# A change to a kernel

A Trainium2 kernel in Tile. Each change is traced through the code before it is run; then its result is given, and at the end why.

## The inputs

From the reference program:

~~~python
kernel_name = 'mk_hybrid_d1_jaxref_r8_02cb15'
~~~

The reference program's inputs, by name, type and shape:

~~~text
L0_attn_a_x: float32 [2, 1024, 256]
L0_attn_a_w_qkv: float32 [256, 288]
L0_attn_a_b_qkv: float32 [288]
L0_attn_a_w_fc: float32 [256, 256]
L0_attn_a_b_fc: float32 [256]
L0_attn_b_Wq: float32 [256, 256]
L0_attn_b_Wk: float32 [256, 256]
L0_attn_b_Wv: float32 [256, 256]
L0_attn_b_Wo: float32 [256, 256]
L0_ffn_w12: float32 [8, 256, 256]
L0_ffn_w3: float32 [8, 256, 128]
L0_ffn_router_w: float32 [8, 256]
L0_ffn_expert_bias: float32 [8]
L0_ffn_sw1: float32 [1024, 256]
L0_ffn_sw2: float32 [1024, 256]
L0_ffn_sw3: float32 [256, 1024]
~~~

## The kernel

This version passes the check below.

~~~python
from collections import deque
from contextlib import ExitStack
from functools import partial
import numpy as np
import concourse.bass as bass
import concourse.tile as tile
from concourse import mybir
from concourse.masks import make_identity
from concourse._compat import with_exitstack
F32 = mybir.dt.float32
I32 = mybir.dt.int32
AF = mybir.ActivationFunctionType
ALU = mybir.AluOpType
AX = mybir.AxisListType
P = 128
BATCH, SEQ, E = 2, 1024, 256
H, D = 16, 16
NG = 4
TB = 512
NTB = BATCH * SEQ // TB
NX, HS, HR = 8, 1024, 128
NS = HS // 128
NT = 2 * SEQ // 128 + NX - 1
EC = E // P
NEG = -1e30
R_SHIFT, R_LO, R_HI = 16, 17, 18
ENGINES = {
    mybir.EngineType.PE,
    mybir.EngineType.DVE,
    mybir.EngineType.Activation,
    mybir.EngineType.Pool,
    mybir.EngineType.SP,
}
SLOPES = [0.5 ** (h * 8.0 / H) for h in range(1, H + 1)]
@with_exitstack
def tile_block(ctx: ExitStack, tc: tile.TileContext, a: dict, out: bass.AP):
    nc = tc.nc
    const = ctx.enter_context(tc.tile_pool(name="const", bufs=1))
    lnp = ctx.enter_context(tc.tile_pool(name="ln", bufs=3))
    ap = ctx.enter_context(tc.tile_pool(name="attn", bufs=2))
    dp = ctx.enter_context(tc.tile_pool(name="attn_dr", bufs=2, space=bass.MemoryType.DRAM))
    fp = ctx.enter_context(tc.tile_pool(name="ffn", bufs=2))
    pool = ctx.enter_context(tc.tile_pool(name="psum", bufs=1, space=bass.MemoryType.PSUM))
    xs = []
    for tb in range(NTB):
        t = const.tile([P, TB // P, E], F32, tag=f"x{tb}", name=f"x{tb}")
        nc.sync.dma_start(t, a["x"][tb * TB : (tb + 1) * TB, :].rearrange("(t p) d -> p t d", p=P))
        xs.append(t)
    def load(name, shape, src, eng):
        t = const.tile(shape, F32, tag=name, name=name)
        eng.dma_start(t, src)
        return t
    def rows(ap):
        return ap.rearrange("(c p) n -> p c n", p=P)
    def attention_weights(s, eng):
        w = {}
        for n in ("wk", "wv"):
            src = a[f"{s}_{n}"]
            w[n] = load(f"{s}_{n}", [P, src.shape[0] // P, src.shape[1]], rows(src), eng)
        w["bias"] = load(f"{s}_bias", list(a[f"{s}_bias"].shape), a[f"{s}_bias"], eng)
        return w
    def load_over(w, n, eng):
        src = a[f"{'ab'[w]}_{n}"]
        t = const.tile([P, src.shape[0] // P, src.shape[1]], F32, tag=n, name=f"{'ab'[w]}_{n}")
        eng.dma_start(t, rows(src))
        ws[w][n] = t
    ws = [attention_weights("a", nc.scalar), None]
    load_over(0, "wq", nc.scalar)
    load_over(0, "wo", nc.scalar)
    bv = load("a_bv", [P, D], a["a_bv"].partition_broadcast(P), nc.scalar)
    bo = load("a_bo", [P, E], a["a_bo"].partition_broadcast(P), nc.scalar)
    nc.vector.tensor_scalar(ws[0]["bias"][:, 0:NG], ws[0]["bias"][:, 0:NG], D**-0.5, None, ALU.mult)
    w_r = load("router", [P, EC, NX], rows(a["router"]), nc.gpsimd)
    e_bias = load("ebias", [P, NX], a["ebias"].partition_broadcast(P), nc.gpsimd)
    w_3 = load("w3", [P, NS, E], a["w3"], nc.gpsimd)
    ws[1] = attention_weights("b", nc.gpsimd)
    ident = const.tile([P, P], F32, tag="ident", name="ident")
    make_identity(nc, ident)
    hidden_keys = const.tile([P, TB], F32, tag="hidden", name="hidden")
    nc.gpsimd.memset(hidden_keys, 0.0)
    nc.gpsimd.affine_select(
        out=hidden_keys[:, TB - P : TB],
        in_=hidden_keys[:, TB - P : TB],
        compare_op=ALU.is_ge,
        fill=NEG,
        base=0,
        pattern=[[-1, P]],
        channel_multiplier=1,
    )
    later_keys = const.tile([P, P], F32, tag="later", name="later")
    nc.gpsimd.memset(later_keys, 0.0)
    nc.gpsimd.affine_select(
        out=later_keys,
        in_=later_keys,
        compare_op=ALU.is_ge,
        fill=NEG,
        base=0,
        pattern=[[1, P]],
        channel_multiplier=-1,
    )
    lower = const.tile([P, NX, NX], F32, tag="lower", name="lower")
    nc.gpsimd.memset(lower, 1.0)
    nc.gpsimd.affine_select(
        out=lower, in_=lower, compare_op=ALU.is_gt, fill=0.0, base=0, pattern=[[1, NX], [-1, NX]], channel_multiplier=0
    )
    before = const.tile([P, P], F32, tag="before", name="before")
    nc.gpsimd.memset(before, 1.0)
    nc.gpsimd.affine_select(
        out=before, in_=before, compare_op=ALU.is_gt, fill=0.0, base=0, pattern=[[1, P]], channel_multiplier=-1
    )
    ones = const.tile([P, P], F32, tag="ones", name="ones")
    nc.gpsimd.memset(ones, 1.0)
    tile_at = const.tile([P, NT], F32, tag="tile_at", name="tile_at")
    nc.gpsimd.iota(tile_at, pattern=[[1, NT]], base=0, channel_multiplier=0, allow_small_or_imprecise_dtypes=True)
    row_at = const.tile([P, 1], F32, tag="row_at", name="row_at")
    nc.gpsimd.iota(row_at, pattern=[[0, 1]], base=0, channel_multiplier=1, allow_small_or_imprecise_dtypes=True)
    sorted_x = [dp.tile([NT * P, E], F32, tag=f"sx{i}", name=f"sx{i}", bufs=1) for i in range(2)]
    sorted_y = [dp.tile([NT * P, E], F32, tag=f"sy{i}", name=f"sy{i}", bufs=1) for i in range(2)]
    zeros = hidden_keys[:, 0:E]
    for t in sorted_x:
        nc.gpsimd.dma_start(t.rearrange("(j p) d -> p j d", p=P), zeros.unsqueeze(1).broadcast_to([P, NT, E]))
    nc.gpsimd.tensor_scalar(w_3, w_3, 0.5, None, ALU.mult)
    ps = [pool.tile([P, 2, 512], F32, tag=f"ps{i}", name=f"ps{i}") for i in range(4)]
    pairs, halves = deque(range(4)), []
    def one():
        if not halves:
            n, _ = two()
            halves.extend([(n, 0), (n, 1)])
        n, j = halves.pop(0)
        return (n, j), ps[n][:, j, :]
    def free_one(at):
        halves.insert(0, at)
        n = at[0]
        if (n, 0) in halves and (n, 1) in halves:
            halves.remove((n, 0))
            halves.remove((n, 1))
            pairs.append(n)
    turns_of = [0] * 4
    def two():
        n = pairs.popleft()
        turns_of[n] += 1
        return n, ps[n]
    def alone(at, ins):
        n, j = at
        own = ins.ins.engine
        key = f"bank{n}_{turns_of[n]}_"
        tc.add_to_no_dep_group(f"{key}{j}_{own}", ins.ins)
        for e in (mybir.EngineType.PE, mybir.EngineType.DVE, mybir.EngineType.Activation):
            if e != own:
                tc.declare_no_dep(ins.ins, group=f"{key}{1 - j}_{e}", reason="another bank of the pair")
    vector = deque()
    queue = deque()
    fill = deque()
    moves = deque()
    later = []
    def after(steps, f):
        later.append([steps, f])
    def chain(*steps):
        def run(i):
            steps[i][1]()
            if i + 1 < len(steps):
                steps[i + 1][0].append(partial(run, i + 1))
        steps[0][0].append(partial(run, 0))
    def layernorm_pieces(s, tb, xh):
        x = xs[tb]
        nt = TB // P
        st = lnp.tile([P, nt, 6], F32, tag="st", name=f"st{s}_{tb}")
        mv = lnp.tile([P, nt, 2], F32, tag="mv", name=f"mv{s}_{tb}")
        rstd = lnp.tile([P, nt], F32, tag="rstd", name=f"rstd{s}_{tb}")
        def stats(t):
            nc.vector.bn_stats(st[:, t, :], x[:, t, :])
            nc.vector.bn_aggr(mv[:, t, :], st[:, t, :])
        ve = lnp.tile([P, nt], F32, tag="ve", name=f"ve{s}_{tb}")
        tmp = lnp.tile([P, nt], F32, tag="tmp", name=f"tmp{s}_{tb}")
        def guess():
            nc.vector.tensor_scalar(ve, mv[:, :, 1], 1e-5, None, ALU.add)
            nc.vector.tensor_scalar(rstd.bitcast(I32), ve.bitcast(I32), 1, None, ALU.arith_shift_right)
            nc.vector.tensor_scalar(
                rstd.bitcast(I32), rstd.bitcast(I32), -1.0, float(0x5F3759DF), ALU.mult, ALU.add
            )
        def newton():
            nc.vector.scalar_tensor_tensor(tmp, ve, -0.5, rstd, ALU.mult, ALU.mult)
            nc.vector.tensor_tensor(tmp, tmp, rstd, ALU.mult)
            nc.vector.scalar_tensor_tensor(rstd, tmp, 1.5, rstd, ALU.add, ALU.mult)
        def apply(t):
            h = lnp.tile([P, E], F32, tag=f"xh{s % 2}", name=f"xh{s}_{tb}_{t}", bufs=8 if s % 2 else 4)
            nc.vector.tensor_scalar(
                h, x[:, t, :], mv[:, t, 0:1], rstd[:, t : t + 1], ALU.subtract, ALU.mult
            )
            xh.append(h)
        return [partial(stats, t) for t in range(nt)] + [guess, newton, newton, newton] + [partial(apply, t) for t in range(nt)]
    xts, xhs, turning = {}, {}, []
    def turn(s, tb, c, xh):
        if c == 0:
            xts[s, tb] = lnp.tile([P, EC, TB], F32, tag=f"xt{s % 2}", name=f"xt{s}_{tb}", bufs=1 + s % 2)
        xt = xts[s, tb]
        n, pt = one()
        for t in range(TB // P):
            alone(n, nc.tensor.transpose(pt[:, t * P : (t + 1) * P], xh[t][:, c * P : (c + 1) * P], ident))
        if c == 0:
            alone(n, nc.vector.tensor_copy(xt[:, c, :], pt))
        else:
            alone(n, nc.scalar.copy(xt[:, c, :], pt))
        free_one(n)
    def normalize(s, tb, then):
        xh = xhs[s, tb] = []
        def turns():
            todo = [partial(turn, s, tb, c, xh) for c in range(EC)] + [then]
            if s % 2:
                queue.extend(todo)
            else:
                turning.append(((s // 2, tb, 0), todo))
        vector.extend(layernorm_pieces(s, tb, xh) + [turns])
    LAG = 10
    units = [(w, tb, g4) for w in range(2) for tb in range(NTB) for g4 in range(NG)]
    qs, ks, vs, maxima = {}, {}, {}, {}
    def multi_query(w):
        return w == 0
    def key_tile(w, tb, g4):
        return ks[w, tb, 0 if multi_query(w) else g4]
    def queries(w, tb, g4):
        n, pq = one()
        for c in range(EC):
            alone(n, nc.tensor.matmul(
                pq,
                ws[w]["wq"][:, c, g4 * P : (g4 + 1) * P],
                xts[2 * w, tb][:, c, :],
                start=(c == 0),
                stop=(c == EC - 1),
            ))
        at = g4 if multi_query(w) else g4 * 2 + tb % 2
        q = ap.tile([P, TB], F32, tag="q", name=f"q{w}{tb}{g4}", bufs=5)
        qs[w, tb, g4] = q
        alone(n, nc.scalar.activation(q, pq, AF.Identity, bias=ws[w]["bias"][:, at : at + 1], scale=D**-0.5))
        free_one(n)
    def keys(w, tb, g4):
        n, pk = one()
        for c in range(EC):
            alone(n, nc.tensor.matmul(
                pk,
                ws[w]["wk"][:, c, g4 * P : (g4 + 1) * P],
                xts[2 * w, tb][:, c, :],
                start=(c == 0),
                stop=(c == EC - 1),
            ))
        k = ap.tile([P, TB], F32, tag="k", name=f"k{w}{tb}{g4}", bufs=9)
        ks[w, tb, g4] = k
        nb = ws[w]["bias"].shape[1]
        alone(n, nc.scalar.activation(k, pk, AF.Identity, bias=ws[w]["bias"][:, nb - 1 : nb]))
        free_one(n)
        if not multi_query(w):
            cols = slice(tb % 2 * TB, (tb % 2 + 1) * TB)
            for j, r in enumerate((R_LO, R_HI)):
                nc.gpsimd.dma_start(k[r:P:32, :], a["ramp"][j, cols].partition_broadcast(4))
    def values(w, tb, k0, vb, nh):
        nk = TB // P
        if k0 == 0:
            v = ap.tile([P, nk, nh, D + 1], F32, tag=f"v{w}", name=f"v{w}{tb}", bufs=3)
            nc.gpsimd.memset(v[:, :, :, D : D + 1], 1.0)
            vs[w, tb] = v
        v = vs[w, tb]
        n, pv = one()
        pv = pv[:, 0 : vb * nh * D].rearrange("p (k h d) -> p k h d", k=vb, d=D)
        for i in range(vb):
            kt = k0 + i
            for c in range(EC):
                alone(n, nc.tensor.matmul(
                    pv[:, i, :, :],
                    xts[2 * w, tb][:, c, kt * P : (kt + 1) * P],
                    ws[w]["wv"][:, c, :],
                    start=(c == 0),
                    stop=(c == EC - 1),
                ))
        if multi_query(w):
            alone(n, nc.vector.tensor_tensor(
                v[:, :, 0, 0:D], pv[:, :, 0, :], bv.unsqueeze(1).broadcast_to([P, nk, D]), ALU.add
            ))
        else:
            alone(n, nc.vector.tensor_copy(v[:, k0 : k0 + vb, :, 0:D], pv))
        free_one(n)
    def pieces(w, tb, g4):
        r = [partial(queries, w, tb, g4)]
        if not multi_query(w) or g4 == 0:
            r.append(partial(keys, w, tb, g4))
        if g4 == 0:
            nh = 1 if multi_query(w) else H
            vb = min(TB // P, TB // (nh * D))
            r += [partial(values, w, tb, k0, vb, nh) for k0 in range(0, TB // P, vb)]
        return r
    def heads(pr, lhs, l0, rhs, c0, c1):
        ns, pair = two()
        for j in range(2):
            r = slice((2 * pr + j) * 32, (2 * pr + j + 1) * 32)
            nc.tensor.matmul(pair[:, j, c0:c1], lhs[r, l0 : l0 + P], rhs[r, c0:c1], start=True, stop=True)
        return ns, pair
    def max_scores(n, t, ck, pr):
        w, tb, g4 = units[n]
        if t == ck == pr == 0:
            maxima[n] = (
                ap.tile([P, NG, TB // P], F32, tag="nm", name=f"nm{n}", bufs=3),
                ap.tile([P, NG, TB // P], F32, tag="mx", name=f"mx{n}", bufs=3),
            )
        wd = (t + 1) * P if ck == tb % 2 else TB
        return heads(pr, qs[w, tb, g4], t * P, key_tile(w, tb - tb % 2 + ck, g4), 0, wd)
    def max_read(n, t, ck, pr, ns, pair):
        w, tb, g4 = units[n]
        nm, mx = maxima[n]
        if ck == tb % 2:
            wd = (t + 1) * P
            for j in range(2):
                h = 2 * pr + j
                junk = ap.tile([P, TB], F32, tag="junk", name=f"junk{n}_{t}_{h}", bufs=1)
                nc.vector.tensor_tensor_reduce(
                    junk[:, 0:wd],
                    pair[:, j, 0:wd],
                    hidden_keys[:, TB - wd : TB],
                    -1.0,
                    -NEG,
                    ALU.add,
                    ALU.min,
                    nm[:, h, t : t + 1],
                )
        else:
            nc.vector.tensor_reduce(mx[:, 2 * pr : 2 * pr + 2, t], pair, AX.X, ALU.max, negate=True)
        pairs.append(ns)
    def max_end(n):
        w, tb, g4 = units[n]
        nm, mx = maxima.pop(n)
        if tb % 2 == 1:
            nc.vector.tensor_tensor(nm, nm, mx, ALU.min)
        bank, pm = one()
        pm = pm[0 : NG * 4, 0:P]
        alone(bank, nc.tensor.transpose(pm, nm.rearrange("p h t -> p (h t)"), ident))
        row = ap.tile([NG * 4, P], F32, tag="row", name=f"row{n}", bufs=2)
        alone(bank, nc.scalar.copy(row, pm))
        free_one(bank)
        nc.sync.dma_start(qs[w, tb, g4][R_SHIFT:P:32, :].rearrange("p (t i) -> p t i", i=P), row)
    def first_query(n, kb):
        return max(0, kb - 4 * (units[n][1] % 2)) * P
    def exp_scores(n, kb, pr):
        w, tb, g4 = units[n]
        k = key_tile(w, tb - tb % 2 + kb // 4, g4)
        return heads(pr, k, kb % 4 * P, qs[w, tb, g4], first_query(n, kb), TB)
    def exp_read(n, kb, pr, ns, pair, e):
        w, tb, g4 = units[n]
        c0 = first_query(n, kb)
        diagonal = kb >= 4 * (tb % 2)
        for j in range(2):
            if diagonal and not multi_query(w) and SLOPES[g4 * 4 + 2 * pr + j] * P > 80:
                blk = pair[:, j, c0 : c0 + P]
                nc.vector.tensor_tensor(blk, blk, later_keys, ALU.add)
        nc.scalar.activation(e[:, 2 * pr : 2 * pr + 2, c0:TB], pair[:, :, c0:TB], AF.Exp)
        pairs.append(ns)
        if diagonal:
            blk = e[:, 2 * pr : 2 * pr + 2, c0 : c0 + P]
            nc.gpsimd.affine_select(
                out=blk,
                in_=blk,
                compare_op=ALU.is_ge,
                fill=0.0,
                base=0,
                pattern=[[0, 2], [1, P]],
                channel_multiplier=-1,
            )
    parts = {}
    def weigh(n, k0, es):
        w, tb, g4 = units[n]
        v = vs[w, tb - tb % 2 + k0 // 4]
        bank, av = one()
        for i, e in enumerate(es):
            c0 = first_query(n, k0 + i)
            for g in range(4):
                alone(bank, nc.tensor.matmul(
                    av[g * 32 : g * 32 + D + 1, c0:TB],
                    v[:, i, 0 if multi_query(w) else g4 * 4 + g, :],
                    e[:, g, c0:TB],
                    start=(i == 0),
                    stop=(i == 3),
                ))
        if k0 == 0:
            u = ap.tile([P, TB], F32, tag="u", name=f"u{n}", bufs=2)
            alone(bank, nc.scalar.copy(u, av))
            parts[n] = u
        else:
            u = parts[n]
            alone(bank, nc.vector.tensor_tensor(u, u, av, ALU.add))
        free_one(bank)
        if k0 == 4 * (tb % 2):
            gather(n, parts.pop(n))
    outs, done = {}, {}
    def gather(n, u):
        w, tb, g4 = units[n]
        if g4 % 2 == 0:
            outs[w, tb] = (
                ap.tile([P, TB], F32, tag="uc", name=f"uc{n}", bufs=3),
                ap.tile([P, TB], F32, tag="rb", name=f"rb{n}", bufs=2),
            )
        uc, rb = outs[w, tb]
        den = ap.tile([P, 16], F32, tag="den", name=f"den{n}", bufs=2)
        p0 = (g4 % 2) * 64
        for g in range(4):
            nc.sync.dma_start(den[g * 32 : (g + 1) * 32, :], u[g * 32 + D : g * 32 + D + 1, :])
        for g in range(4):
            nc.sync.dma_start(uc[p0 + g * D : p0 + (g + 1) * D, :], u[g * 32 : g * 32 + D, :])
        after(2, partial(divide, n, den, uc, rb))
    def divide(n, den, uc, rb):
        w, tb, g4 = units[n]
        nc.vector.reciprocal(den, den)
        row = dp.tile([4, TB], F32, tag="dr", name=f"dr{n}", bufs=2)
        nc.sync.dma_start(row.rearrange("g (p c) -> (g p) c", c=16), den)
        p0 = (g4 % 2) * 64
        for g in range(4):
            nc.sync.dma_start(rb[p0 + g * D : p0 + (g + 1) * D, :], row[g, :].partition_broadcast(D))
        if g4 % 2 == 1:
            after(2, partial(multiply, n, uc, rb))
    def multiply(n, uc, rb):
        w, tb, g4 = units[n]
        nc.gpsimd.tensor_tensor(uc, uc, rb, ALU.mult)
        done.setdefault((w, tb), []).append(uc)
        if g4 == NG - 1:
            for t in range(0, TB // P, 2):
                queue.append(partial(project, w, tb, t))
            queue.append(partial(start_ffn, w, tb))
            if (w, tb) == (0, NTB - 1):
                queue.append(partial(load_over, 1, "wo", nc.sync))
    def project(w, tb, t0):
        n, po = one()
        po = po.rearrange("p (k d) -> p k d", k=2)
        for k in range(2):
            for g in range(2):
                alone(n, nc.tensor.matmul(
                    po[:, k, :],
                    done[w, tb][g][:, (t0 + k) * P : (t0 + k + 1) * P],
                    ws[w]["wo"][:, g, :],
                    start=(g == 0),
                    stop=(g == 1),
                ))
        x = xs[tb][:, t0 : t0 + 2, :]
        alone(n, nc.vector.tensor_tensor(x, x, po, ALU.add))
        free_one(n)
    picks, placed, scattered = {}, {}, set()
    def routing(ln, tb, then):
        xt = xts[ln, tb]
        nt = TB // P
        n = f"{ln}_{tb}"
        f, t0 = (ln // 2) * BATCH + tb // 2, tb % 2 * nt
        if t0 == 0:
            picks[f] = [fp.tile([P, 2 * nt, NX], F32, tag=x, name=f"{x}{f}", bufs=1) for x in ("p0", "p1", "cw")]
        m0, m1, cw = (x[:, t0 : t0 + nt, :] for x in picks[f])
        def small(x, shape):
            return fp.tile(shape, F32, tag=x, name=f"{x}{n}", bufs=1)
        sg, sel, rank, top = (small(x, [P, nt, NX]) for x in ("sg", "sel", "rank", "top"))
        tot = small("tot", [P, nt])
        full = [P, nt, NX, NX]
        gt, eq = small("gt", full), small("eq", full)
        other = sel.unsqueeze(2).broadcast_to(full)
        own = sel.unsqueeze(3).broadcast_to(full)
        def scores():
            bank, pr = one()
            pr = pr[:, 0 : nt * NX].rearrange("p (t e) -> p t e", e=NX)
            for t in range(nt):
                for c in range(EC):
                    mm = nc.tensor.matmul(
                        pr[:, t, :], xt[:, c, t * P : (t + 1) * P], w_r[:, c, :], start=(c == 0), stop=(c == EC - 1)
                    )
                    alone(bank, mm)
            alone(bank, nc.scalar.activation(sg, pr, AF.Tanh, scale=0.5))
            free_one(bank)
        def selection():
            nc.vector.tensor_scalar(sg, sg, 0.5, 0.5, ALU.mult, ALU.add)
            nc.vector.tensor_tensor(sel, sg, e_bias.unsqueeze(1).broadcast_to([P, nt, NX]), ALU.add)
        def better():
            nc.vector.tensor_tensor(gt, other, own, ALU.is_gt)
        def equal():
            nc.vector.tensor_tensor(eq, other, own, ALU.is_equal)
        def equal_before():
            nc.vector.tensor_tensor(eq, eq, lower.unsqueeze(1).broadcast_to(full), ALU.mult)
        def ranks():
            nc.vector.tensor_tensor(gt, gt, eq, ALU.add)
            nc.vector.tensor_reduce(rank, gt, AX.X, ALU.add)
        def best():
            nc.vector.tensor_scalar(m0, rank, 0.5, None, ALU.is_lt)
            nc.vector.tensor_scalar(m1, rank, 1.0, None, ALU.is_equal)
            nc.vector.scalar_tensor_tensor(top, rank, 1.5, sg, ALU.is_lt, ALU.mult)
        def shares():
            nc.vector.tensor_reduce(tot, top, AX.X, ALU.add)
            nc.vector.tensor_scalar(tot, tot, 1e-9, None, ALU.add)
            nc.vector.reciprocal(tot, tot)
            nc.vector.scalar_tensor_tensor(
                cw, top, 0.5, tot.unsqueeze(2).broadcast_to([P, nt, NX]), ALU.mult, ALU.mult
            )
        v = [(vector, x) for x in (selection, better, equal, equal_before, ranks, best, shares)]
        chain((queue, scores), *v, (queue, then))
    def places(f):
        nt = SEQ // P
        m0, m1, cw = picks.pop(f)
        def small(x, shape, dt=F32):
            return fp.tile(shape, dt, tag=x, name=f"{x}{f}", bufs=1)
        both, at = small("both", [P, nt, NX]), small("at", [P, nt, NX])
        counts = small("counts", [P, 2, nt, NX])
        count, tiles, first, end = (small(x, [P, NX]) for x in ("count", "tiles", "first", "end"))
        tiles_i = small("tiles_i", [P, NX], I32)
        part = small("part", [P, NX, NX])
        row = small("row", [P, 2, nt])
        past, expert = small("eq", [P, NT, NX]), small("expert", [P, NT])
        pos = fp.tile([P, 2, nt], I32, tag="pos", name=f"pos{f}", bufs=2)
        share = fp.tile([P, 2, nt], F32, tag="share", name=f"share{f}", bufs=2)
        wrow = fp.tile([P, NT], I32, tag="wrow", name=f"wrow{f}", bufs=2)
        placed[f] = pos, share, wrow
        def either():
            nc.vector.tensor_tensor(both, m0, m1, ALU.add)
        def counting():
            bank, pc = one()
            pc = pc[:, 0 : 2 * nt * NX]
            for k, lhs in enumerate((before, ones)):
                mm = nc.tensor.matmul(
                    pc[:, k * nt * NX : (k + 1) * nt * NX],
                    lhs,
                    both.rearrange("p t e -> p (t e)"),
                    start=True,
                    stop=True,
                )
                alone(bank, mm)
            alone(bank, nc.scalar.copy(counts.rearrange("p k t e -> p (k t e)"), pc))
            free_one(bank)
        def tiling():
            nc.vector.tensor_reduce(count, counts[:, 1, :, :].rearrange("p t e -> p e t"), AX.X, ALU.add)
            nc.vector.tensor_scalar(tiles_i, count, float(P - 1), None, ALU.add)
            nc.vector.tensor_scalar(tiles_i, tiles_i, 7, None, ALU.arith_shift_right)
            nc.vector.tensor_copy(tiles, tiles_i)
        def starts():
            nc.vector.tensor_tensor(part, lower, tiles.unsqueeze(1).broadcast_to([P, NX, NX]), ALU.mult)
            nc.vector.tensor_reduce(first, part, AX.X, ALU.add)
            nc.vector.tensor_tensor(end, first, tiles, ALU.add)
            nc.vector.tensor_scalar(at[:, 0, :], first, float(P), None, ALU.mult)
        def along(t0, t1):
            for t in range(t0, t1):
                nc.vector.tensor_tensor(at[:, t + 1, :], at[:, t, :], counts[:, 1, t, :], ALU.add)
        def within():
            nc.vector.tensor_tensor(at, at, counts[:, 0, :, :], ALU.add)
        def pick(m, what, to):
            nc.vector.tensor_tensor(both, m, what, ALU.mult)
            nc.vector.tensor_reduce(to, both, AX.X, ALU.add)
        def passed():
            nc.vector.tensor_copy(pos, row)
            nc.vector.tensor_tensor(
                past,
                tile_at.unsqueeze(2).broadcast_to([P, NT, NX]),
                end.unsqueeze(1).broadcast_to([P, NT, NX]),
                ALU.is_ge,
            )
        def weights():
            nc.vector.tensor_reduce(expert, past, AX.X, ALU.add)
            nc.vector.tensor_scalar(expert, expert, float(NX - 1), float(P), ALU.min, ALU.mult)
            nc.vector.tensor_scalar(wrow, expert, row_at[:, 0:1], None, ALU.add)
            for t in range(nt):
                moves.append(partial(scatter, f, t))
        v = [tiling, starts, partial(along, 0, 4), partial(along, 4, nt - 1), within]
        v += [partial(pick, m, at, row[:, k, :]) for k, m in enumerate((m0, m1))]
        v += [partial(pick, m, cw, share[:, k, :]) for k, m in enumerate((m0, m1))]
        v += [passed, weights]
        chain((vector, either), (queue, counting), *[(vector, x) for x in v])
    def by_row(ap):
        return bass.IndirectOffsetOnAxis(ap, 0)
    def scatter(f, t):
        pos = placed[f][0]
        h = xhs[(f // BATCH) * 2 + 1, f % BATCH * 2 + t // 4][t % 4]
        for k in range(2):
            d = nc.gpsimd.indirect_dma_start(sorted_x[f % 2], by_row(pos[:, k, t : t + 1]), h, None)
            tc.declare_no_dep(d.ins, group=f"scatter{f}", reason="rows of one writer each")
            tc.add_to_no_dep_group(f"scatter{f}", d.ins)
            nc.gpsimd.nop()
        if t == SEQ // P - 1:
            scattered.add(f)
            moves.append(partial(begin_routed, f))
    blocks = [(ln, tb, c) for ln in (1, 3) for tb in range(NTB) for c in range(NS)]
    loaded = {}
    def load_block(i):
        if i < len(blocks):
            w = fp.tile([P, EC, 2 * P], F32, tag="w12", name=f"w{i}", bufs=3)
            nc.sync.dma_start(w, a["w12"][i % NS])
            loaded[i] = w
    gates, hs = {}, {}
    def gate(i):
        ln, tb, c = blocks[i]
        load_block(i + 2)
        n, gu = two()
        for k in range(EC):
            mm = nc.tensor.matmul(
                gu[:, 0, :], loaded[i][:, k, 0:P], xts[ln, tb][:, k, :], start=(k == 0), stop=(k == EC - 1)
            )
            alone((n, 0), mm)
        h = fp.tile([P, TB], F32, tag="h", name=f"h{i}", bufs=5)
        alone((n, 0), nc.scalar.activation(h, gu[:, 0, :], AF.Tanh, scale=0.5))
        alone((n, 0), nc.vector.scalar_tensor_tensor(h, h, 1.0, gu[:, 0, :], ALU.add, ALU.mult))
        gates[i] = n, gu, h
    def linear(i):
        ln, tb, c = blocks[i]
        n, gu, h = gates.pop(i)
        w = loaded.pop(i)
        for k in range(EC):
            mm = nc.tensor.matmul(
                gu[:, 1, :], w[:, k, P : 2 * P], xts[ln, tb][:, k, :], start=(k == 0), stop=(k == EC - 1)
            )
            alone((n, 1), mm)
        alone((n, 1), nc.vector.tensor_tensor(h, h, gu[:, 1, :], ALU.mult))
        pairs.append(n)
        hs[i] = h
    def shared_out(i0, t0):
        ln, tb, c0 = blocks[i0]
        bank, po = one()
        po = po.rearrange("p (k d) -> p k d", k=2)
        for k in range(2):
            cols = slice((t0 + k) * P, (t0 + k + 1) * P)
            for i in range(4):
                alone(bank, nc.tensor.matmul(po[:, k, :], hs[i0 + i][:, cols], w_3[:, c0 + i, :], start=(i == 0), stop=(i == 3)))
        x = xs[tb][:, t0 : t0 + 2, :]
        alone(bank, nc.vector.tensor_tensor(x, x, po, ALU.add))
        free_one(bank)
    turned, tile_w, tile_h = {}, {}, {}
    def group(g):
        return range(2 * g, min(2 * g + 2, NT))
    def fetch_weights(f, g):
        wrow = placed[f][2]
        for j in group(g):
            w = fp.tile([P, 3 * E], F32, tag="wt", name=f"wt{f}_{j}", bufs=4)
            nc.gpsimd.indirect_dma_start(w, None, a["w_e"], by_row(wrow[:, j : j + 1]))
            tile_w[f, j] = w
    def fetch_tokens(f, g):
        n = len(group(g))
        if n:
            xr = fp.tile([P, 2, E], F32, tag="xr", name=f"xr{f}_{g}", bufs=2)
            j0 = 2 * g * P
            nc.sync.dma_start(
                xr[:, 0:n, :], sorted_x[f % 2][j0 : j0 + n * P, :].rearrange("(k p) d -> p k d", p=P)
            )
            turned[f, g] = xr
    def turn_tiles(f, g):
        if 2 * g >= NT:
            return
        xr = turned[f, g]
        n = len(group(g))
        bank, pt = one()
        pt = pt.rearrange("p (c k i) -> p c k i", c=EC, k=2)
        for k in range(n):
            for c in range(EC):
                alone(bank, nc.tensor.transpose(pt[:, c, k, :], xr[:, k, c * P : (c + 1) * P], ident))
        xt = fp.tile([P, EC, 2, P], F32, tag="xst", name=f"xst{f}_{g}", bufs=2)
        alone(bank, nc.vector.tensor_copy(xt[:, :, 0:n, :], pt[:, :, 0:n, :]))
        free_one(bank)
        turned[f, g] = xt
    def hidden_tiles(f, g):
        xt = turned.pop((f, g))
        n = len(group(g))
        bank, gu = one()
        gu = gu.rearrange("p (j k i) -> p j k i", j=2, k=2)
        for k, i in enumerate(group(g)):
            w = tile_w[f, i]
            for j in range(2):
                for c in range(EC):
                    cols = slice(c * E + j * P, c * E + (j + 1) * P)
                    mm = nc.tensor.matmul(
                        gu[:, j, k, :], w[:, cols], xt[:, c, k, :], start=(c == 0), stop=(c == EC - 1)
                    )
                    alone(bank, mm)
        h = fp.tile([P, 2, P], F32, tag="ht", name=f"ht{f}_{g}", bufs=2)
        alone(bank, nc.scalar.activation(h[:, 0:n, :], gu[:, 0, 0:n, :], AF.Tanh, scale=0.5))
        alone(
            bank,
            nc.vector.scalar_tensor_tensor(h[:, 0:n, :], h[:, 0:n, :], 1.0, gu[:, 0, 0:n, :], ALU.add, ALU.mult),
        )
        alone(bank, nc.vector.tensor_tensor(h[:, 0:n, :], h[:, 0:n, :], gu[:, 1, 0:n, :], ALU.mult))
        free_one(bank)
        tile_h[f, g] = h
    def out_tiles(f, g):
        h = tile_h.pop((f, g))
        n = len(group(g))
        bank, py = one()
        py = py.rearrange("p (k d) -> p k d", k=2)
        for k, i in enumerate(group(g)):
            w = tile_w.pop((f, i))
            alone(bank, nc.tensor.matmul(py[:, k, :], h[:, k, :], w[:, 2 * E : 3 * E], start=True, stop=True))
        y = fp.tile([P, 2, E], F32, tag="yt", name=f"yt{f}_{g}", bufs=1)
        alone(bank, nc.scalar.copy(y[:, 0:n, :], py[:, 0:n, :]))
        free_one(bank)
        j0 = 2 * g * P
        nc.sync.dma_start(
            sorted_y[f % 2][j0 : j0 + n * P, :].rearrange("(k p) d -> p k d", p=P), y[:, 0:n, :]
        )
    def collect(f, t):
        pos = placed[f][0]
        for k in range(2):
            y = fp.tile([P, E], F32, tag="yg", name=f"yg{f}_{t}_{k}", bufs=4)
            nc.gpsimd.indirect_dma_start(y, None, sorted_y[f % 2], by_row(pos[:, k, t : t + 1]))
            back[f, t, k] = y
    def combine(f, t):
        share = placed[f][1]
        tb = f % BATCH * 2 + t // 4
        x = xs[tb][:, t % 4, :]
        for k in range(2):
            nc.vector.scalar_tensor_tensor(x, back.pop((f, t, k)), share[:, k, t : t + 1], x, ALU.mult, ALU.add)
        if t % 4 == 3:
            part_done((f // BATCH) * 2 + 1, tb)
    back, done_parts = {}, {}
    def part_done(ln, tb):
        done_parts[ln, tb] = done_parts.get((ln, tb), 0) + 1
        if done_parts[ln, tb] == 2:
            if ln == 1:
                normalize(2, tb, partial(ready.add, (1, tb)))
            else:
                nc.sync.dma_start(out[tb * TB : (tb + 1) * TB, :].rearrange("(t p) d -> p t d", p=P), xs[tb])
    def collect_all(f):
        nt = SEQ // P
        for t in range(nt):
            moves.append(partial(collect, f, t))
            if t:
                moves.append(partial(combine, f, t - 1))
        moves.append(partial(combine, f, nt - 1))
    ready, waiting, shared_done = set(), [], set()
    def start_ffn(w, tb):
        waiting.append((2 * w + 1, tb))
    def next_ffn():
        if waiting:
            ln, tb = waiting[0]
            n = (ln // 2) * NTB + tb
            if n < 2 or (n - 2 in shared_done and n // 2 - 1 in scattered and not rest):
                waiting.pop(0)
                normalize(ln, tb, partial(ffn, ln, tb))
    def shared_pieces(ln, tb, c0):
        i0 = ((ln // 2) * NTB + tb) * NS
        r, late = [], []
        for c in range(c0, c0 + 4):
            r += [(1.7, partial(gate, i0 + c)), (1.7, partial(linear, i0 + c))]
        return r, [(3.4, partial(shared_out, i0 + c0, t)) for t in range(0, TB // P, 2)]
    def shared_end(ln, tb):
        shared_done.add((ln // 2) * NTB + tb)
        part_done(ln, tb)
    def ffn(ln, tb):
        f = (ln // 2) * BATCH + tb // 2
        if tb % 2 == 0:
            routing(ln, tb, lambda: None)
        else:
            routing(ln, tb, partial(places, f))
        h0, y0 = shared_pieces(ln, tb, 0)
        h1, y1 = shared_pieces(ln, tb, 4)
        y1.append((0.0, partial(shared_end, ln, tb)))
        if tb % 2 == 0:
            fill.extend(h0 + h1[:2] + y0 + h1[2:] + y1)
        elif f < 2 * BATCH - 1:
            fill.extend(h0 + h1[:2] + y0 + h1[2:] + y1)
            rest[f] = deque()
        else:
            fill.extend(h0 + h1[:2] + y0)
            rest[f] = deque(h1[2:] + y1)
    rest = {}
    def begin_routed(f):
        for g in range(2):
            fetch_weights(f, g)
            fetch_tokens(f, g)
        after(3, partial(routed, f, rest.pop(f)))
    def routed(f, between):
        def hide(g):
            turn_tiles(f, g + 1)
            fetch_tokens(f, g + 2)
            hidden_tiles(f, g)
        def put(g):
            out_tiles(f, g)
            fetch_weights(f, g + 2)
        fill.append((0.5, partial(turn_tiles, f, 0)))
        for g in range((NT + 1) // 2):
            fill.append((2.1, partial(hide, g)))
            if between:
                fill.append(between.popleft())
            fill.append((0.9, partial(put, g)))
        fill.extend(between)
        fill.append((0.0, partial(after, 2, partial(collect_all, f))))
    def added_bias(tb):
        nc.gpsimd.tensor_tensor(xs[tb], xs[tb], bo.unsqueeze(1).broadcast_to([P, TB // P, E]), ALU.add)
        ready.add((0, tb))
    max_steps, exp_steps = [], []
    for n, (w, tb, g4) in enumerate(units):
        max_steps += [(n, t, ck) for t in range(TB // P) for ck in range(tb % 2 + 1)]
        exp_steps += [(n, kb) for kb in range(4 * (tb % 2) + 4)]
    def prepare(n):
        queue.extend(pieces(*units[n]))
        if units[n] == (0, NTB - 1, NG - 1):
            queue.append(partial(load_over, 1, "wq", nc.sync))
        queue.append(partial(prepared.add, n))
    RATE = 1.5
    prepared, ended = set(), {}
    with tc.manual_schedule(engines=ENGINES):
        load_block(0)
        load_block(1)
        normalize(0, 0, partial(added_bias, 0))
        while vector:
            vector.popleft()()
        asked, normed = 0, 1
        ending, weighing, es = None, None, []
        im = ix = i = 0
        credit = 0.0
        total = len(max_steps)
        while ix < total or weighing or later or queue or vector or fill or waiting or moves:
            m = x = None
            if im < total and max_steps[im][0] in prepared:
                m = max_steps[im]
                im += 1
            lag = im - ix > LAG or im == total or not m
            if ix < im and lag and ended.get(exp_steps[ix][0], i) <= i - 2:
                x = exp_steps[ix]
                ix += 1
            for half in range(2):
                if m:
                    got = max_scores(*m, half)
                if x:
                    got_x = exp_scores(*x, 1 - half)
                if m:
                    max_read(*m, half, *got)
                if weighing:
                    weigh(*weighing)
                    weighing = None
                if x and half == 0:
                    es.append(ap.tile([P, 4, TB], F32, tag="e", name=f"e{ix}", bufs=4))
                if x:
                    exp_read(*x, 1 - half, *got_x, es[-1])
                if turning and asked < len(units) and turning[0][0] == units[asked]:
                    queue.extend(turning.pop(0)[1])
                cur = max_steps[im - 1][0] if im else -1
                if asked < len(units) and asked <= cur + 1 and units[asked][:2] in ready:
                    prepare(asked)
                    asked += 1
                if normed < NTB and cur >= 0 and units[cur][:2] == (0, normed - 1):
                    normalize(0, normed, partial(added_bias, normed))
                    normed += 1
                for _ in range(1 if m or x else 4):
                    if vector:
                        vector.popleft()()
                    if queue:
                        queue.popleft()()
                for _ in range(2 if m or x else 8):
                    if moves:
                        moves.popleft()()
                credit = min(credit + RATE, 2 * RATE)
                while fill and credit > 0:
                    cost, f = fill.popleft()
                    f()
                    credit -= cost
                if half == 1 and ending is not None:
                    max_end(ending)
                    ended[ending] = i
                    ending = None
                next_ffn()
            if x and x[1] % 4 == 3:
                weighing, es = (x[0], x[1] - 3, es), []
            if m and (im == total or max_steps[im][0] != m[0]):
                ending = m[0]
            for y in [y for y in later if y[0] <= 0]:
                later.remove(y)
                y[1]()
            for y in later:
                y[0] -= 1
            i += 1
        assert not es and len(pairs) == 4
def _heads_cols(w):
    r = np.zeros((w.shape[0], H, 32), np.float32)
    r[:, :, :D] = w.reshape(w.shape[0], H, D)
    return r.reshape(w.shape[0], H * 32)
def _arrays(i):
    i = {k: np.asarray(v) for k, v in i.items()}
    a = {}
    a["x"] = i["L0_attn_a_x"].reshape(BATCH * SEQ, E)
    w, bias = i["L0_attn_a_w_qkv"], i["L0_attn_a_b_qkv"]
    a["a_wq"] = _heads_cols(w[:, :E])
    wk = np.zeros((E, 4, 32), np.float32)
    wk[:, :, :D] = w[:, None, E : E + D]
    a["a_wk"] = wk.reshape(E, P)
    a["a_wv"] = w[:, E + D :]
    a["a_wo"] = i["L0_attn_a_w_fc"]
    a["a_bv"], a["a_bo"] = bias[E + D :], i["L0_attn_a_b_fc"]
    def quadrants(rows):
        return np.concatenate([rows, np.zeros((4, 32 - rows.shape[1]), np.float32)], 1).reshape(P)
    one = np.zeros((4, 32), np.float32)
    one[:, R_SHIFT] = 1.0
    cols = [quadrants(x) for x in bias[:E].reshape(NG, 4, D)]
    key = one.copy()
    key[:, :D] = bias[E : E + D]
    a["a_bias"] = np.stack([*cols, key.reshape(P)], 1)
    a["b_wq"] = _heads_cols(i["L0_attn_b_Wq"].T)
    a["b_wk"] = _heads_cols(i["L0_attn_b_Wk"].T)
    a["b_wv"] = i["L0_attn_b_Wv"].T
    a["b_wo"] = i["L0_attn_b_Wo"].T
    slope = np.array(SLOPES, np.float32).reshape(NG, 4)
    cols = np.zeros((NG, 2, 4, 32), np.float32)
    cols[:, 0, :, R_LO] = slope
    cols[:, 1, :, R_HI] = slope
    a["b_bias"] = np.concatenate([cols.reshape(-1, P).T, one.reshape(P, 1)], 1)
    pos = np.arange(SEQ)
    a["ramp"] = np.stack([pos - TB // 2, pos - TB - TB // 2]).astype(np.float32)
    a["router"] = i["L0_ffn_router_w"].T
    a["ebias"] = i["L0_ffn_expert_bias"]
    def gated(gate, lin):
        w = np.stack([gate, lin], 1).transpose(0, 3, 1, 2).reshape(-1, EC, P, 2 * P)
        return w.transpose(0, 2, 1, 3)
    a["w12"] = gated(i["L0_ffn_sw1"].reshape(NS, P, E), i["L0_ffn_sw2"].reshape(NS, P, E))
    a["w3"] = i["L0_ffn_sw3"].T.reshape(NS, P, E).transpose(1, 0, 2)
    w = gated(i["L0_ffn_w12"][:, :HR], i["L0_ffn_w12"][:, HR:]).reshape(NX, P, 2 * E)
    a["w_e"] = np.concatenate([w, i["L0_ffn_w3"].transpose(0, 2, 1)], 2).reshape(NX * P, 3 * E)
    return {k: np.ascontiguousarray(v) for k, v in a.items()}
def kernel(**inputs):
    import concourse.bacc as bacc
    from concourse.bass_utils import run_bass_kernel_spmd
    nc = bacc.Bacc("TRN2", target_bir_lowering=False, num_devices=1)
    arrays, args = {}, {}
    for name, v in _arrays(inputs).items():
        arrays[f"in_{name}_dram"] = v
        args[name] = nc.dram_tensor(f"in_{name}_dram", v.shape, mybir.dt.from_np(v.dtype), kind="ExternalInput").ap()
    out = nc.dram_tensor("out_0_dram", (BATCH * SEQ, E), F32, kind="ExternalOutput").ap()
    with tile.TileContext(nc) as tc:
        tile_block(tc, args, out)
    r = run_bass_kernel_spmd(nc, [arrays], core_ids=[0])
    return r.results[0]["out_0_dram"].reshape(BATCH, SEQ, E)
~~~

## The check

Each version is built for the chip and then run in the instruction-level simulator with its race detector on. The run must end, and the outputs must be finite and agree with the reference within bounds. A version can fail by a data race, a semaphore race, a deadlock, NaN or inf, wrong values, a read of memory that it has not written, or a refusal by the build. The simulator fills memory that was never written with NaN and refuses most reads of bytes that still belong to an earlier tile. Tile gives a tile its slot at its first write; tiles of one tag take their slots in the order in which the code first writes them, while other ready work may be reordered; a deadlock over slots is found when the kernel is built.

## Change 1, to the kernel above

~~~diff
--- before.py
+++ after.py
@@ -580,32 +580,28 @@
             w = fp.tile([P, EC, 2 * P], F32, tag="w12", name=f"w{i}", bufs=3)
             nc.sync.dma_start(w, a["w12"][i % NS])
             loaded[i] = w
-    gates, hs = {}, {}
+    hs = {}
     def gate(i):
         ln, tb, c = blocks[i]
         load_block(i + 2)
-        n, gu = two()
+        bank, pg = one()
         for k in range(EC):
-            mm = nc.tensor.matmul(
-                gu[:, 0, :], loaded[i][:, k, 0:P], xts[ln, tb][:, k, :], start=(k == 0), stop=(k == EC - 1)
-            )
-            alone((n, 0), mm)
+            mm = nc.tensor.matmul(pg, loaded[i][:, k, 0:P], xts[ln, tb][:, k, :], start=(k == 0), stop=(k == EC - 1))
+            alone(bank, mm)
         h = fp.tile([P, TB], F32, tag="h", name=f"h{i}", bufs=5)
-        alone((n, 0), nc.scalar.activation(h, gu[:, 0, :], AF.Tanh, scale=0.5))
-        alone((n, 0), nc.vector.scalar_tensor_tensor(h, h, 1.0, gu[:, 0, :], ALU.add, ALU.mult))
-        gates[i] = n, gu, h
+        alone(bank, nc.scalar.activation(h, pg, AF.Tanh, scale=0.5))
+        alone(bank, nc.vector.scalar_tensor_tensor(h, h, 1.0, pg, ALU.add, ALU.mult))
+        free_one(bank)
+        hs[i] = h
     def linear(i):
         ln, tb, c = blocks[i]
-        n, gu, h = gates.pop(i)
         w = loaded.pop(i)
+        bank, pl = one()
         for k in range(EC):
-            mm = nc.tensor.matmul(
-                gu[:, 1, :], w[:, k, P : 2 * P], xts[ln, tb][:, k, :], start=(k == 0), stop=(k == EC - 1)
-            )
-            alone((n, 1), mm)
-        alone((n, 1), nc.vector.tensor_tensor(h, h, gu[:, 1, :], ALU.mult))
-        pairs.append(n)
-        hs[i] = h
+            mm = nc.tensor.matmul(pl, w[:, k, P : 2 * P], xts[ln, tb][:, k, :], start=(k == 0), stop=(k == EC - 1))
+            alone(bank, mm)
+        alone(bank, nc.vector.tensor_tensor(hs[i], hs[i], pl, ALU.mult))
+        free_one(bank)
     def shared_out(i0, t0):
         ln, tb, c0 = blocks[i0]
         bank, po = one()
@@ -795,11 +791,11 @@
         while vector:
             vector.popleft()()
         asked, normed = 0, 1
-        ending, weighing, es = None, None, []
+        ending, es = None, []
         im = ix = i = 0
         credit = 0.0
         total = len(max_steps)
-        while ix < total or weighing or later or queue or vector or fill or waiting or moves:
+        while ix < total or later or queue or vector or fill or waiting or moves:
             m = x = None
             if im < total and max_steps[im][0] in prepared:
                 m = max_steps[im]
@@ -808,20 +804,15 @@
             if ix < im and lag and ended.get(exp_steps[ix][0], i) <= i - 2:
                 x = exp_steps[ix]
                 ix += 1
+            got = [(max_scores(*m, half) if m else None, exp_scores(*x, 1 - half) if x else None) for half in range(2)]
+            if x:
+                es.append(ap.tile([P, 4, TB], F32, tag="e", name=f"e{ix}", bufs=4))
             for half in range(2):
+                if x:
+                    exp_read(*x, 1 - half, *got[half][1], es[-1])
                 if m:
-                    got = max_scores(*m, half)
-                if x:
-                    got_x = exp_scores(*x, 1 - half)
-                if m:
-                    max_read(*m, half, *got)
-                if weighing:
-                    weigh(*weighing)
-                    weighing = None
-                if x and half == 0:
-                    es.append(ap.tile([P, 4, TB], F32, tag="e", name=f"e{ix}", bufs=4))
-                if x:
-                    exp_read(*x, 1 - half, *got_x, es[-1])
+                    max_read(*m, half, *got[half][0])
+            for half in range(2):
                 if turning and asked < len(units) and turning[0][0] == units[asked]:
                     queue.extend(turning.pop(0)[1])
                 cur = max_steps[im - 1][0] if im else -1
@@ -850,7 +841,8 @@
                     ending = None
                 next_ffn()
             if x and x[1] % 4 == 3:
-                weighing, es = (x[0], x[1] - 3, es), []
+                weigh(x[0], x[1] - 3, es)
+                es = []
             if m and (im == total or max_steps[im][0] != m[0]):
                 ending = m[0]
             for y in [y for y in later if y[0] <= 0]:
~~~

### Trace

1. The hunks, in order.
- Hunk 1, `gate`/`linear`: each now takes a single bank through `one()` and returns it with `free_one(bank)`. The `gates` dict is gone, and `hs[i] = h` moves to `gate`. Tags `h` (5) and `w12` (3) are unchanged.
- Hunk 2, loop state: `weighing` is removed from the initial values and from the `while` test.
- Hunk 3, loop body: all four score groups are issued first (up to four `two()` calls), then the reads, with exp before max. The tile `e` is made between them. The bookkeeping sits in its own `for half` loop.
- Hunk 4: `weigh` is called in the iteration of its fourth step, before the `later` loop.

2. Pair accounting. There are four pairs, `deque(range(4))`, and a full iteration calls `two()` four times before any `pairs.append(ns)`. Is every pair free at that point? The old `gate` kept a pair until `linear` ran, so the old form would have raised an IndexError here. In the new code every `one()` user is `turn`, `queries`, `keys`, `values`, `max_end`, `weigh`, `project`, `scores`, `counting`, `shared_out`, `turn_tiles`, `hidden_tiles`, `out_tiles`, `gate` or `linear`, and each calls `free_one` in its own body. For one call, `halves` becomes [(n,0),(n,1)] and (n,0) is popped. `free_one` puts (n,0) back, finds both halves, removes them and appends n. So `halves` is empty and `pairs` holds four between calls. `load_block`, called inside `gate`, takes no bank.

3. First trip with m only: scores take pairs 0 and 1, and both max reads append them. A middle trip with m and x: half 0 takes max(pr 0) on A and exp(pr 1) on B, half 1 takes max(pr 1) on C and exp(pr 0) on D. The reads return B, A, D, C, leaving four again. Last trips with x only take two. `assert not es and len(pairs) == 4` therefore holds on the pairs.

4. Do the reads match their scores? `got[half]` holds `(max_scores(*m, half), exp_scores(*x, 1 - half))`, each a tuple (ns, pair). The reads use `exp_read(*x, 1 - half, *got[half][1], es[-1])` and `max_read(*m, half, *got[half][0])`. The same half and pr are used on both sides. `maxima[n]` is created in `max_scores` at pr 0, before its `max_read`. When m is None the first entry is None and is not touched.

5. PSUM conflicts in the score groups. `heads` puts j=0 and j=1 in separate banks, and four groups use four separate pairs, so eight banks. Different row tiles (rows 0-31 up to 96-127) could then run together; the PSUM page of the Trainium skill forbids different row tiles writing one bank at once, but here each matmul has its own bank. When a pair is reused, can an earlier row tile still be writing it? Each pair is read by DVE or ACT over both banks between uses, and the new matmul must wait for that reader. `heads` calls no `alone`, so its dependencies stay tracked.

6. The `alone` groups in `gate`. The key is `bank{n}_{turns_of[n]}_`, and `two()` inside `one()` increments the turn. With only half 0 in use during a turn, group `1 - j` has no members, so no needed edge is dropped. ACT's tanh and DVE's `scalar_tensor_tensor` both read `pg`; the second reads `h`, which the first writes, so they are ordered. The accumulation in each bank begins with `start=(k == 0)` and ends before release, so no other group in the bank can clear its bits midway.

7. `h` and `hs`. `linear` computes `hs[i] * pl` in place; `hs[i]` is written by `gate(i)`, queued just before it. The fill order `h0 + h1[:2] + y0` gives gates and linears 0..4, then `shared_out` of 0..3, so five `h` slots are filled before the first release is needed by the sixth. In `routed`, `between.popleft()` keeps gate before linear, with other fill steps in between; no bank is held over them now. One PSUM operand appears in each DVE instruction, which is legal.

8. `e` slots, 4 buffers. Steps kb 0..3 fill four tiles; `weigh` is issued at the end of the fourth iteration. The fifth `e` is first written by `exp_read` in the next trip, after `weigh` in code. So the release of each slot precedes the new write in program order, and PE does not wait on anything later. PE does stall for the exp and the `affine_select` of the last step, which costs time only: those depend on score matmuls already issued.

9. `weigh` one iteration earlier. Are its inputs issued? `vs[w, ...]` comes from `values` in `prepare`, and x belongs to a unit whose max steps required `prepared`. `es` has four complete tiles: both halves of the fourth were issued this trip. `es = []` after the call leaves the four tiles in the passed list.

10. `after(2, divide)`: added in trip i before the `later` loop, counts 2 to 1 to 0, runs in trip i+2; `multiply` in i+4. The old call also preceded the same trip's `later` loop, so the whole chain moves by one trip together. Shortest unit is 4 steps, so `gather(n+1)` is at i+4 or later. `den` (2): `gather(n+2)` follows `divide(n)`. `rb` (2): its slot is rewritten in a `divide` at least 16 trips later, after `multiply`. `uc` (3): with tb 2, the tile needing the pair-2 slot of tb 1 is first written 12 trips after the last gather of tb 1, while `multiply` is at +4 and two `project` calls follow through `queue`. Entry to that queue comes no later than before.

11. Does an earlier `start_ffn` break a gate? `next_ffn` still tests `n - 2 in shared_done and n // 2 - 1 in scattered and not rest`, which are data conditions, not trip counts. `project` steps precede `start_ffn` in the queue, so the layernorm reads a finished `xs[tb]`.

12. Loop end. The final x step calls `weigh` in its own trip, and its `after` entry keeps `later` non-empty, so removing `weighing` from the test loses no work. `ended[...] <= i - 2` and `max_end` at `half == 1` are unchanged, so the shift row is loaded before the exp scores of that unit. `max_end` uses one half when four pairs are free.

13. Weighing. The riskiest new access is the fourth `two()` at the top of a trip, with every pair needed at once; `free_one(bank)` in `gate` and in `linear` closes it, since no bank outlives its step. The next is `weigh` reading fresh `e` tiles, ordered by tracked dependencies. No new operand, shape or slot cycle was found. The forecast is that the version passes.

Verdict before the run: it passes the check (chance of passing: 91 in 100).

### Result

The version passed the check. It also gave the right result on a Trainium2 chip.

## Why change 1 passed

A near version deadlocked:

~~~text
DeadlockException: Deadlock detected!
Tile e5_523 (needed by I-524, InstActivation from kernel.py::352) is waiting for a slot of tag 'e' of pool 'attn' (bufs=4); all of that tag's slots are held by e1_413, e2_435, e3_458, e4_491.
If the tiles on a line above must be live at the same time, raise bufs= for their tag or give some of them another tag.
  line 911, in kernel: with tile.TileContext(nc) as tc:
~~~

From that version to this one:

~~~diff
--- before.py
+++ after.py
@@ -783,5 +783,5 @@
             queue.append(partial(load_over, 1, "wq", nc.sync))
         queue.append(partial(prepared.add, n))
-    RATE = 1.3
+    RATE = 1.5
     prepared, ended = set(), {}
     with tc.manual_schedule(engines=ENGINES):
@@ -792,9 +792,9 @@
             vector.popleft()()
         asked, normed = 0, 1
-        ending, weighing, es = None, None, []
+        ending, es = None, []
         im = ix = i = 0
         credit = 0.0
         total = len(max_steps)
-        while ix < total or weighing or later or queue or vector or fill or waiting or moves:
+        while ix < total or later or queue or vector or fill or waiting or moves:
             m = x = None
             if im < total and max_steps[im][0] in prepared:
@@ -813,7 +813,4 @@
                 if m:
                     max_read(*m, half, *got[half][0])
-            if weighing:
-                weigh(*weighing)
-                weighing = None
             for half in range(2):
                 if turning and asked < len(units) and turning[0][0] == units[asked]:
@@ -845,5 +842,6 @@
                 next_ffn()
             if x and x[1] % 4 == 3:
-                weighing, es = (x[0], x[1] - 3, es), []
+                weigh(x[0], x[1] - 3, es)
+                es = []
             if m and (im == total or max_steps[im][0] != m[0]):
                 ending = m[0]
~~~

The easiest place to break was the four `e` slots, `bufs=4`. `weigh` takes the tiles of four steps together, so all four stay live until its matmuls, and the fifth `e` gets a slot only after them. The order of the calls decides here, because it also decides the pair: called after the reads, `weigh` takes through `one()` the pair that the trip's first `exp_read` appended, so its matmuls wait for that Exp.

In the version that passed, the fourth step of a group ends its trip with `weigh(x[0], x[1] - 3, es)`. The next trip's `exp_read(..., es[-1])` is the first write of the fifth `e` and comes later.

The near version set `weighing` at the end of the trip and called `weigh(*weighing)` in the next one, after the loop of `exp_read` and `max_read`. The fifth tile's Exp thus came before the release it needed. The message says this: `e5_523`, needed by an InstActivation, waits while `e1_413`, `e2_435`, `e3_458`, `e4_491` hold every slot.

The kernel before the change also deferred `weigh`, but called it in half 0 ahead of that trip's first `exp_read`.

The rule comes from the message and the code: a slot of a tag is freed only after its tile's last access, for `e` the read by `weigh`. PSUM holds because `gate` and `linear` each call `free_one(bank)`, leaving four pairs for the four score calls.

The trace in hindsight. Step 8 decided it: `weigh` is issued before the next trip's `exp_read` first writes a fifth `e`.

Step 5 is false in "Each pair is read by DVE or ACT over both banks between uses": a turn taken through `one()` touches only half 0; only score turns use both banks.

Step 10 is false in "the tile needing the pair-2 slot of tb 1 is first written 12 trips after" if "pair-2" means the second `uc` of tb 1: with three `uc` slots, 12 trips belongs to the slot of that block's first `uc`, which is pair 2 when pairs are counted from 0 across the blocks, and of that one the sentence holds; its second is reused at the first gather of tb 3, at least 4 × 4 + 8 = 24 trips after.

Step 3 is false in "scores take pairs 0 and 1": two `turn` calls and one each of `queries`, `keys` and `values` come first, and each moves one pair to the back of `pairs`, so the first m-only trip takes pairs 1 and 2.

None of these changes the conclusion. The result settles the doubts over pairs and slots; no step rested on left-out lines.

To carry over. When a hand-ordered schedule regroups or defers a consumer that reads several tiles of one tag together, check that it is issued before the next first write of that tag once all `bufs` slots are live.
